# A change to a kernel

A Trainium2 kernel in raw Bass. Each change is traced through the code before it is run; then its result is given, and at the end why.

## The inputs

From the reference program:

~~~python
kernel_name = 'mk_sandwich_d1_jaxref_r8_4fcaf9'
~~~

The reference program's inputs, by name, type and shape:

~~~text
L0_attn_x: float32 [32, 256, 128]
L0_attn_in_proj_w: float32 [128, 512]
L0_attn_conv_w: float32 [256, 1, 3]
L0_attn_conv_b: float32 [256]
L0_attn_x_proj_w: float32 [256, 288]
L0_attn_dt_proj_w: float32 [256, 256]
L0_attn_dt_proj_b: float32 [256]
L0_attn_out_proj_w: float32 [256, 128]
L0_attn_A_log: float32 [256, 16]
L0_attn_D_param: float32 [256]
L0_ffn_gate_w: float32 [16, 128]
L0_ffn_Wg: float32 [16, 256, 128]
L0_ffn_Wu: float32 [16, 256, 128]
L0_ffn_Wd: float32 [16, 128, 256]
L0_ffn_Ws_g: float32 [256, 128]
L0_ffn_Ws_u: float32 [256, 128]
L0_ffn_Ws_d: float32 [128, 256]
~~~

## The kernel

This version passes the check below. Parts that the changes do not touch are left out, as marked.

~~~python
from contextlib import ExitStack
import numpy as np
import concourse.bass as bass
from concourse import mybir
F32 = mybir.dt.float32
BF16 = mybir.dt.bfloat16
ALU = mybir.AluOpType
ACT = mybir.ActivationFunctionType
AX = mybir.AxisListType
P = 128
EPS = 1e-5
LOG = "natural_log"
LOG_EXP = "natural_log_exp_and_others"
def build(nc, a, out):
    B, S, DM = a["x"].shape
    TOK = B * S
    TILES = TOK // P
    DI = a["w_z"].shape[1]
    H2 = DI // P
    NG = DI // 64
    NSP = 8
    PAIRS = B // 2
    N = 2 * S
    CH = N // P
    STEPS = H2 * 4
    ITEMS = 2 * STEPS
# ... lines 27 to 33 stand in the diff
        def sem(name, ctx=top):
            return ctx.enter_context(nc.semaphore(name))
        X = sb("X", [P, TILES, DM])
        ident = sb("ident", [P, P])
        stats = sb("stats", [P, TILES, 6])
        mv = sb("mv", [P, TILES, 2])
        lnv = sb("lnv", [P, TILES])
        rstd = sb("rstd", [P, TILES])
# ... lines 42 to 56 stand in the diff
            return ctx.enter_context(nc.sbuf_tensor(name, shape, dt))
        def sem(name):
            return ctx.enter_context(nc.semaphore(name))
        w_z = sb("w_z", [P, DI])
# ... lines 61 to 85 stand in the diff
        w_xdT = dup[:, 1, 1, 0, 0, :].rearrange("p (k n) -> p k n", k=2)
        w_dt = dup[:, 1, 1, 0, 1, :].rearrange("p (k n) -> p k n", k=2)
# ... lines 88 to 95 stand in the diff
        SMALL = 16 * len(small)
        x_in = [sem(f"x_in{i}") for i in range(4)]
        w_loaded = sem("w_loaded")
        conv_loaded = sem("conv_loaded")
        id_zero = sem("id_zero")
        id_ready = sem("id_ready")
# ... lines 102 to 104 left out
        decay_ready = sem("decay_ready")
        wc_ready = sem("wc_ready")
        skip_ready = sem("skip_ready")
        wp_ready = sem("wp_ready")
        wd_ready = sem("wd_ready")
        stats_ready = sem("stats_ready")
        mv_ready = sem("mv_ready")
        ln_ready = sem("ln_ready")
        rstd_ready = sem("rstd_ready")
# ... lines 114 to 125 stand in the diff
        mp_free = sem("mp_free")
# ... lines 127 to 143 stand in the diff
        BEFORE = (CONV0, CONV1, DELTA0, DELTA1, BC, Z0, Z1)
        before = BEFORE.index
        def place(n, stage):
            if is_at(n, 0):
                return 9 + stage - (stage > OUT)
            if is_at(n, PAIRS - 1):
                return 8 * n + 6
            return 8 * n + 8 + stage
        def over_pairs(eng, body):
            body(0, 0, 0, True, False)
            with eng.Fori(0, (PAIRS - 4) // 2) as j:
                body(2 * j + 1, 1, j, False, False)
                body(2 * j + 2, 0, j + 1, False, False)
            for n in range(PAIRS - 3, PAIRS):
# ... lines 158 to 167 stand in the diff
                if not (isinstance(no, int) and no == 0):
                    pe.wait_ge(mp_free, no)
                u = uz[:, 1 - par, 2:4, :]
                if stage in (CONV0, CONV1):
                    h = stage - CONV0
                    for tap in range(3):
                        last = nc.tensor.matmul(mp[:].rearrange("p (b t) -> p b t", b=2),
                                                w_conv[:, tap, h * P:(h + 1) * P],
                                                xhT[:, bass.ds(2 * m, 2), tap:tap + S], start=(tap == 0), stop=(tap == 2))
                elif stage in (Z0, Z1):
                    h = stage - Z0
                    last = nc.tensor.matmul(mp[:].rearrange("p (b t) -> p b t", b=2),
                                            w_z[:, h * P:(h + 1) * P],
                                            xhT[:, bass.ds(2 * m, 2), 1:S + 1], start=True, stop=True)
                elif stage in (DELTA0, DELTA1):
                    h = stage - DELTA0
                    pe.wait_ge(silu_done, m + 1)
                    for c in range(2):
                        last = nc.tensor.matmul(mp[:], w_delta[:, c, h * P:(h + 1) * P], u[:, c, :],
# ... lines 187 to 193 stand in the diff
                pe.wait_ge(gate_done, 2 * m + 2)
                for c in range(CH):
                    for h in range(H2):
                        last = nc.tensor.matmul(mp[:, c * DM:(c + 1) * DM], uz[:, par, h, c * P:(c + 1) * P],
                                                w_out[:, h, :], start=(h == 0), stop=(h == 1))
                last.then_inc(mp_ready, 1)
# ... lines 200 to 214 stand in the diff
                    if n >= 4:
                        pe.wait_ge(tp_free, n - 3)
                    for c in range(CH):
                        last = nc.tensor.transpose(tp[:, n % 4, c * P:(c + 1) * P], xh[:, n % 4, c, :], ident[:])
                    last.then_inc(tp_ready, 1)
            pe.wait_ge(id_ready, 1)
# ... lines 221 to 224 left out
            pe.wait_ge(tp_free, 1)
            project(CONV0, 0, 0, before(CONV0))
            project(CONV1, 0, 0, before(CONV1))
            for c in range(2):
                for r in range(2):
                    last = nc.tensor.matmul(wp[:, c, 0:DI], w_xdT[:, r, c * P:(c + 1) * P], w_dt[:, r, :],
                                            start=(r == 0), stop=(r == 1))
            last.then_inc(wp_ready, 1)
            pe.wait_ge(wd_ready, 1)
# ... lines 234 to 239 stand in the diff
            project(Z1, 0, 0, before(Z1))
            turn(3)
# ... lines 242 to 259 stand in the diff
                        sums(n, par, s - 1)
                    no = place(n, s)
                    if s == OUT:
                        if not first:
                            output(n - 1, 1 - par, no)
                    elif s in (CONV0, CONV1):
                        if not is_at(n, PAIRS - 2, PAIRS - 1):
                            project(s, n + 2, par, no)
                    elif not last:
# ... lines 269 to 296 stand in the diff
                    h = stage - CONV0
                    last = nc.scalar.activation(uz[:, 1 - par, 2 + h, :], mp[:], ACT.Identity, bias=conv_b[:, h:h + 1])
                elif stage in (Z0, Z1):
# ... lines 300 to 335 stand in the diff
                act.wait_ge(ln_ready, part + 1)
                nc.scalar.activation(rstd[:, t0:t1], lnv[:, t0:t1], ACT.Exp, scale=-0.5).then_inc(rstd_ready, 1)
            def turned(q):
                for n in range(QP * q, QP * q + QP):
                    act.wait_ge(tp_ready, n + 1)
                    nc.scalar.activation(xhT[:, 2 * n:2 * n + 2, 1:S + 1], tp[:, n % 4, :].rearrange("p (b t) -> p b t", b=2),
                                         ACT.Copy).then_inc(tp_free, 1)
            for tile, name in small:
                act.dma_start(tile, a[name]).then_inc(w_loaded, 16)
            act.dma_start(conv_rows, a["conv_w"].unsqueeze(0).broadcast_to([P, 3, DI])).then_inc(conv_loaded, 16)
            act.wait_ge(eps_ready, 1)
            inverse(0, 0, QT)
            act.wait_ge(decay_ready, 1)
            nc.scalar.activation(decay[:], decay[:], ACT.Exp).then_inc(exp_ready, 1)
# ... lines 350 to 353 left out
            act.wait_ge(mp_free, 2)
            nc.scalar.activation(uz[:, 1, 2:4, :], uz[:, 1, 2:4, :], ACT.Silu).then_inc(silu_done, 1)
            act.wait_ge(wp_ready, 1)
            nc.scalar.activation(w_delta[:], wp[:, :, 0:DI], ACT.Copy).then_inc(wd_ready, 1)
            nc.scalar.preload_act_table_set(LOG_EXP)
# ... lines 359 to 383 stand in the diff
                            act.wait_ge(mp_free, 8 * n + 6)
                            nc.scalar.activation(uz[:, par, 0:2, :], uz[:, par, 0:2, :], ACT.Silu).then_inc(silu_done, 1)
                        else:
                            evacuate(CONV1, n + 1, 1 - par, 8 if first else 8 * n + 7)
                            act.wait_ge(mp_free, 9 if first else 8 * n + 8)
                            nc.scalar.activation(uz[:, par, :, :], uz[:, par, :, :], ACT.Silu).then_inc(silu_done, 1)
                        nc.scalar.preload_act_table_set(LOG_EXP)
                    elif s == OUT + 1:
                        if not first:
                            evacuate(OUT, n - 1, 1 - par, no)
                    elif s == CONV0 + 1:
                        if not is_at(n, PAIRS - 2, PAIRS - 1):
                            evacuate(CONV0, n + 2, par, no)
# ... lines 397 to 440 stand in the diff
                    if i in (0, 8):
                        pool.wait_ge(dup_in[par][h], 64 * uses + 64)
                    if i == 0:
                        pool.wait_ge(b_in[par], 32 * uses + 32)
                    if i % 2 == 0 and not (first and i < RING):
                        pool.wait_ge(sum_done, STEPS * n + (i - RING) // 2 + 1)
# ... lines 447 to 473 stand in the diff
                    dve.wait_ge(silu_done, n + 2)
                nc.vector.tensor_tensor(uz[:, par, h, :], yp[:], uz[:, par, h, :], ALU.mult).then_inc(gate_done, 1)
            def statistics(t0, t1):
                for t in range(t0, t1):
                    nc.vector.bn_stats(stats[:, t, :], X[:, t, :]).then_inc(stats_ready, 1)
                for t in range(t0, t1):
                    dve.wait_ge(stats_ready, t + 1)
                    nc.vector.bn_aggr(mv[:, t, :], stats[:, t, :]).then_inc(mv_ready, 1)
            def norm(q):
                for n in range(QP * q, QP * q + QP):
                    if n >= 4:
                        dve.wait_ge(tp_ready, n - 3)
                    for c in range(CH):
                        t = CH * n + c
                        nc.vector.tensor_scalar(xh[:, n % 4, c, :], X[:, t, :], mv[:, t, 0:1], rstd[:, t:t + 1],
                                                ALU.subtract, ALU.mult).then_inc(xh_ready, 1)
            nc.vector.memset(eps[:], EPS).then_inc(eps_ready, 1)
            dve.wait_ge(x_in[0], 16)
            statistics(0, QT)
            dve.wait_ge(w_loaded, SMALL)
            nc.vector.tensor_scalar(decay[:], decay[:], 60.0, None, ALU.min).then_inc(decay_ready, 1)
            dve.wait_ge(conv_loaded, 16)
            nc.vector.tensor_tensor(w_conv[:], conv_rows, w_u.unsqueeze(1).broadcast_to([P, 3, DI]), ALU.mult
                                    ).then_inc(wc_ready, 1)
# ... lines 498 to 503 stand in the diff
            dve.wait_ge(exp_ready, 1)
            nc.vector.tensor_scalar(decay[:], decay[:], -1.0, None, ALU.mult).then_inc(decay_ready, 1)
            for i in range(1, 4):
                dve.wait_ge(x_in[i], 16)
# ... lines 508 to 572 stand in the diff
                sp.dma_start(X[:, i * QT:(i + 1) * QT, :], x_v[:, i * QT:(i + 1) * QT, :]).then_inc(x_in[i], 16)
            spread(0, 0, 0)
            spread(1, 1, 0)
            with sp.Fori(0, (PAIRS - 2) // 2) as j:
                spread(2 * j + 2, 0, j + 1)
                spread(2 * j + 3, 1, j + 1)
# ... lines 579 to 585 stand in the diff
    FH = F // P
    PAIRS, N, CH = B // 2, 2 * S, 2 * S // P
    GB = P // E
    GROUPS = B // GB
    SLOTS = E * CAP
    EG = SLOTS // P
    Y = O
    with ExitStack() as ctx:
        def sb(name, shape, dt=F32, c=ctx):
            return c.enter_context(nc.sbuf_tensor(name, shape, dt))
        def ps(name, shape, c):
            return c.enter_context(nc.psum_tensor(name, shape, F32))
        def sems(c, *names):
            return [c.enter_context(nc.semaphore(n)) for n in names]
# ... lines 600 to 616 left out
        with ExitStack() as c:
# ... lines 618 to 630 left out
            tp, lp, yp = ps("tp3", [P, N], c), ps("lp3", [P, N], c), ps("yp3", [P, N], c)
# ... lines 632 to 644 left out
            soft, exp_done, sc_ready, turned_s, found, taken, spread, expanded, w_expanded, sl_ready, sl_out = sems(
# ... lines 646 to 649 left out
            so_ready, mo_ready, lo_ready, ro_ready, on_ready = sems(c, "so_ready", "mo_ready", "lo_ready", "ro_ready", "on_ready")
            sx_ready, mx_ready, lx_ready, rx_ready, x_ready = sems(c, "sx_ready", "mx_ready", "lx_ready", "rx_ready", "x_ready")
# ... lines 652 to 662 left out
            def _(sp):
                for tile, name in ((gate_wT, "gate_wT"), (wsgT, "wsgT"), (wsuT, "wsuT"), (wsdT, "wsdT")):
                    sp.dma_start(tile[:], a[name]).then_inc(wf_loaded, 16)
            @block.gpsimd
            def _(pool):
                nc.gpsimd.memset(mask_e[:], 0.0).then_inc(ones_set, 1)
                nc.gpsimd.memset(mask_b[:], 1.0).then_inc(ones_set, 1)
                nc.gpsimd.iota(i_t[:], pattern=[[1, S]], base=0, channel_multiplier=0).then_inc(iota_ready, 1)
                nc.gpsimd.iota(i_p[:], pattern=[[P, 2]], base=0, channel_multiplier=1).then_inc(iota_ready, 1)
                pool.wait_ge(ones_set, 2)
                nc.gpsimd.affine_select(out=mask_b[:], in_=mask_b[:], compare_op=ALU.is_ge, fill=0.0, base=0,
                                        pattern=[[-E, GB]], channel_multiplier=1).then_inc(masks_ready, 1)
                pool.wait_ge(masks_ready, 1)
                nc.gpsimd.affine_select(out=mask_b[:], in_=mask_b[:], compare_op=ALU.is_ge, fill=0.0, base=E - 1,
                                        pattern=[[E, GB]], channel_multiplier=-1).then_inc(masks_ready, 1)
                for n in range(GB):
                    if n:
# ... lines 680 to 689 stand in the diff
                                            best[:, g].unsqueeze(1).broadcast_to([P, E, CAP]), ALU.mult).then_inc(w_expanded, 1)
            @block.scalar
            def _(act):
                def inverse(g, mvt, r, l, ready, l_ready, r_ready):
                    act.wait_ge(ready, 2 * g + 2)
                    nc.scalar.activation(lno[:, l, bass.ds(g * GT, GT)], mvt[:, bass.ds(g * GT, GT), 1], ACT.Ln,
                                         scale=1.0 / P, bias=eps[:, 0:1]).then_inc(l_ready, 1)
                    act.wait_ge(l_ready, g + 1)
                    nc.scalar.activation(r[:, bass.ds(g * GT, GT)], lno[:, l, bass.ds(g * GT, GT)], ACT.Exp,
                                         scale=-0.5).then_inc(r_ready, 1)
# ... lines 700 to 938 left out
        XG = sb("XG", [P, E, B, CAP])
# ... lines 940 to 957 left out
def is_at(n, *values):
    return isinstance(n, int) and n in values
def gather(nc, XG, normed, idx_x, pick_b, col_t, load_weights, k):
    E, B, CAP = XG.shape[1:]
    SLOTS, GB, DM = E * CAP, pick_b.shape[1], k["DM"]
    with ExitStack() as c:
        def sb(name, shape, dt=F32):
            return c.enter_context(nc.sbuf_tensor(name, shape, dt))
# ... lines 966 to 970 left out
        xp = c.enter_context(nc.psum_tensor("xp", [P, 2, SLOTS], F32))
# ... lines 972 to 1022 left out
            def middle(n, par):
                act.wait_ge(rest_ready, n + 1)
                if not is_at(n, 0, 1):
                    act.wait_ge(xp_ready, n - 1)
                nc.scalar.activation(x_lo[:, par:par + 1, 0], xt[:, bass.ds(n, 1)], ACT.Copy).then_inc(mid_ready, 1)
# ... lines 1028 to 1066 left out
            def low(n, par):
                pool.wait_ge(mid_ready, n + 1)
                nc.gpsimd.tensor_tensor(x_lo[:, par:par + 1, 1], xt[:, bass.ds(n, 1)], x_lo[:, par:par + 1, 0], ALU.subtract
                                        ).then_inc(low_ready, 1)
# ... lines 1071 to 1082 left out
def run_experts(nc, XG, XO, first_out, weights, w_in, load_weights):
    E, B, CAP = XG.shape[1:]
    wg, wu, wd = weights
    FH = wd.shape[2]
    CB = B // 2
    M = CB * CAP
    DM = wd.shape[3]
    BT = P // CAP
    EP = P // CAP
    with ExitStack() as c:
        def sb(name, shape):
            return c.enter_context(nc.sbuf_tensor(name, shape, F32))
# ... lines 1095 to 1097 left out
        dp = c.enter_context(nc.psum_tensor("dpx", [P, 2, M], F32))
# ... lines 1099 to 1182 left out
def scatter(nc, X, Y, made, row_t, slot_i, slot_w, eps, out_v, k):
    S, DM, TILES = k["S"], k["DM"], k["TILES"]
    B, EG = k["B"], len(made)
# ... lines 1186 to 1188 left out
    DE = EG // 2
    AE = EG - DE
    slot_ib, slot_wb = (v[:].rearrange("p e g b -> p e (g b)") for v in (slot_i, slot_w))
    with ExitStack() as c:
        def sb(name, shape):
            return c.enter_context(nc.sbuf_tensor(name, shape, F32))
# ... lines 1195 to 1198 left out
        mean, lnv, rstd, shift = [sb(n, [P, TILES]) for n in ("mean5", "lnv5", "rstd5", "shift5")]
        yp = c.enter_context(nc.psum_tensor("yss", [P, 2, 512], F32))
# ... lines 1201 to 1248 left out
        def _(dve):
            def places(n, par):
                if not is_at(n, 0, 1):
                    dve.wait_ge(yp_ready, n - 1)
                for e in range(DE):
                    ins = nc.vector.tensor_scalar(put[:, par, e, :], row_t[:], slot_ib[:, e, bass.ds(n, 1)],
# ... lines 1255 to 1287 left out
            def add(g):
# ... lines 1289 to 1325 left out
def lay_out(inputs):
    i = {n.removeprefix("L0_"): np.asarray(v) for n, v in inputs.items()}
    DI, E, F, D = i["attn_out_proj_w"].shape[0], *i["ffn_Wg"].shape
    def rows(w):
        return np.ascontiguousarray(w.reshape(-1, P, w.shape[1]).transpose(1, 0, 2))
    wx = i["attn_x_proj_w"]
    bc = np.concatenate([wx[:, DI + 16:DI + 32], wx[:, DI:DI + 16]], 1)
    return {
        "x": np.ascontiguousarray(i["attn_x"]),
        "w_u": np.ascontiguousarray(i["attn_in_proj_w"][:, 0:DI]),
        "w_z": np.ascontiguousarray(i["attn_in_proj_w"][:, DI:]),
        "conv_w": np.ascontiguousarray(i["attn_conv_w"][:, 0, :].T),
# ... lines 1338 to 1344 stand in the diff
        "dskip": np.ascontiguousarray(i["attn_D_param"].reshape(-1, P).T),
        "gate_wT": np.ascontiguousarray(i["ffn_gate_w"].T),
        "wgT": np.ascontiguousarray(i["ffn_Wg"].transpose(2, 0, 1)),
        "wuT": np.ascontiguousarray(i["ffn_Wu"].transpose(2, 0, 1)),
        "wdT": np.ascontiguousarray(i["ffn_Wd"].reshape(E, D, F // P, P).transpose(3, 0, 2, 1)),
# ... lines 1350 to 1353 left out
~~~

## The check

Each version is built for the chip and then run in the instruction-level simulator with its race detector on. The run must end, and the outputs must be finite and agree with the reference within bounds. A version can fail by a data race, a semaphore race, a deadlock, NaN or inf, wrong values, a read of memory that it has not written, or a refusal by the build. The simulator fills memory that was never written with NaN and refuses most reads of bytes that still belong to an earlier tile.

## Change 1, to the kernel above

~~~diff
--- before.py
+++ after.py
@@ -27,7 +27,7 @@
     SPI = 2
     x_v = a["x"].rearrange("b (c p) d -> p (b c) d", p=P)
     out_v = out.rearrange("b (c p) d -> p (b c) d", p=P)
-    b_rows = nc.dram_tensor("b_rows", (2, 16, N), F32, kind="Internal").ap()
+    bc_rows = nc.dram_tensor("bc_rows", (2, 32, N), F32, kind="Internal").ap()
     with ExitStack() as top:
         def sb(name, shape, dt=F32, ctx=top):
             return ctx.enter_context(nc.sbuf_tensor(name, shape, dt))
@@ -42,15 +42,17 @@
         eps = sb("eps", [P, 1])
         xhT = sb("xhT", [P, B, S + 2])
         O = xhT[:, :, 0:S].rearrange("p b (c d) -> p b c d", d=DM)
-        mamba(nc, a, X, xhT, O, ident, stats, mv, lnv, rstd, eps, x_v, b_rows,
+        x_back = [sem(f"x_back{i}") for i in range(2)]
+        mamba(nc, a, X, xhT, O, ident, stats, mv, lnv, rstd, eps, x_v, bc_rows, x_back,
               dict(B=B, S=S, DM=DM, TILES=TILES, DI=DI, H2=H2, NG=NG, NSP=NSP, PAIRS=PAIRS, N=N,
                    CH=CH, STEPS=STEPS, ITEMS=ITEMS, SPI=SPI))
-        experts(nc, a, X, O, xhT, ident, eps, out_v, dict(B=B, S=S, DM=DM, TILES=TILES))
-def mamba(nc, a, X, xhT, O, ident, stats, mv, lnv, rstd, eps, x_v, b_rows, k):
+        experts(nc, a, X, O, xhT, ident, eps, out_v, x_back, dict(B=B, S=S, DM=DM, TILES=TILES))
+def mamba(nc, a, X, xhT, O, ident, stats, mv, lnv, rstd, eps, x_v, bc_rows, x_back, k):
     B, S, DM, TILES, DI, H2, NG = (k[n] for n in ("B", "S", "DM", "TILES", "DI", "H2", "NG"))
     NSP, PAIRS, N, CH, STEPS, ITEMS, SPI = (
         k[n] for n in ("NSP", "PAIRS", "N", "CH", "STEPS", "ITEMS", "SPI"))
     RING = 8
+    LAG = 4
     SP1 = S + 2
     with ExitStack() as ctx:
         def sb(name, shape, dt=F32):
@@ -61,25 +63,26 @@
         w_conv = sb("w_conv", [P, 3, DI])
         conv_b = sb("conv_b", [P, H2])
         w_delta = sb("w_delta", [P, 2, DI])
-        w_bc = sb("w_bc", [P, 2, P])
+        w_bc = sb("w_bc", [P, 2, 32])
         dt_b = sb("dt_b", [P, H2])
         w_out = sb("w_out", [P, 2, DM])
         decay = sb("decay", [P, NG * NSP])
         dskip = sb("dskip", [P, H2])
+        neg_ident = sb("neg_ident", [P, P])
+        zeros = sb("zeros", [P, 2 * SPI, 1])
         skip_diag = sb("skip_diag", [P, H2, P])
         fold = sb("fold", [P, 64])
-        pick = sb("pick", [P, NSP, P], BF16)
         uz = sb("uz", [P, 2, 4, N])
         dd = sb("dd", [P, 2, H2, N])
-        relux, absx = dd[:, 0], dd[:, 1]
-        onep = sb("onep", [P, H2, N])
+        delta, absx = dd[:, 0], dd[:, 1]
+        relux = sb("relux", [P, H2, N])
+        logx = sb("logx", [P, H2, N])
         dup = sb("dup", [P, 2, 2, H2, 2, N])
-        bcf = sb("bcf", [P, N])
-        c3 = sb("c3", [P, 2, N], BF16)
+        bcf = sb("bcf", [32, N])
         b_dup = sb("b_dup", [P, 2, NSP, N])
+        c_dup = X[:].rearrange("p (k t) d -> p k (t d)", k=2).rearrange("p k (s n) -> p k s n", s=NSP)
         states = sb("states", [P, RING, SPI, N])
-        da = ctx.enter_context(nc.psum_tensor("da", [P, 2, SPI, N], F32))
-        cb = ctx.enter_context(nc.psum_tensor("cb", [P, SPI, N], F32))
+        da = ctx.enter_context(nc.psum_tensor("da", [P, 3, SPI, N], F32))
         yp = ctx.enter_context(nc.psum_tensor("yp", [P, N], F32))
         mp = ctx.enter_context(nc.psum_tensor("mp", [P, N], F32))
         xh = dup[:, 1, 0].rearrange("p h g (c d) -> p (h g) c d", d=DM)
@@ -88,8 +91,8 @@
         w_rest = dup[:, 1, 1, 1].rearrange("p g n -> p (g n)")
         w_u = w_rest[:, 0:DI]
         conv_rows = w_rest[:, DI:4 * DI].rearrange("p (k n) -> p k n", k=3)
-        tp = da[:].rearrange("p k s n -> p (k s) n")
-        wp = cb
+        tp = da[:, 0:2].rearrange("p k s n -> p (k s) n")
+        wp = da[:, 2]
         QT, QP = TILES // 4, PAIRS // 4
         small = [(w_u, "w_u"), (w_z[:], "w_z"), (conv_b[:], "conv_b"), (w_xdT, "w_xdT"), (w_dt, "w_dt"),
                  (w_bc[:], "w_bc"), (dt_b[:], "dt_b"), (w_out[:], "w_out"), (decay[:], "a_log"), (dskip[:], "dskip")]
@@ -114,12 +117,11 @@
         xh_ready = sem("xh_ready")
         tp_ready = sem("tp_ready")
         tp_free = sem("tp_free")
-        da_zeroed = sem("da_zeroed")
         da_ready = sem("da_ready")
         dbu_ready = sem("dbu_ready")
         scan_done = sem("scan_done")
-        hc_ready = sem("hc_ready")
-        cb_ready = sem("cb_ready")
+        hc_dve = sem("hc_dve")
+        hc_pool = sem("hc_pool")
         sum_done = sem("sum_done")
         gate_done = sem("gate_done")
         mp_ready = sem("mp_ready")
@@ -127,17 +129,15 @@
         silu_done = sem("silu_done")
         sp_exp = sem("sp_exp")
         sp_one = sem("sp_one")
-        sp_ready = sem("sp_ready")
+        sp_log = sem("sp_log")
         sp_lost = sem("sp_lost")
-        sp_fixed = sem("sp_fixed")
+        sp_sum = sem("sp_sum")
+        zeros_set = sem("zeros_set")
         delta_ready = sem("delta_ready")
-        du_ready = [sem(f"du_ready{h}") for h in range(H2)]
-        c_hi = sem("c_hi")
-        c_rest = sem("c_rest")
-        c_mid = sem("c_mid")
-        c3_ready = sem("c3_ready")
+        du_ready = sem("du_ready")
         rows_out = [sem(f"rows_out{i}") for i in range(2)]
         b_in = [sem(f"b_in{i}") for i in range(2)]
+        c_in = [sem(f"c_in{i}") for i in range(2)]
         dup_in = [[sem(f"dup_in{i}{h}") for h in range(H2)] for i in range(2)]
         block = ctx.enter_context(nc.Block())
         DELTA0, DELTA1, OUT, BC, Z0, Z1, CONV0, CONV1 = range(8)
@@ -158,10 +158,28 @@
                 body(n, n % 2, n // 2, False, n == PAIRS - 1)
         def item(i):
             return i // 8, SPI * (i % 8 // 2), i % 2
-        def factors_of(i, par):
-            return onep if i == 2 else da[:, (i - (i > 2) + par) % 2]
+        ON_POOL = (1, 4, 7, 10, 13)
+        POOL_C = len(ON_POOL)
+        DVE_C = ITEMS - POOL_C
+        BUFFER = (0, 1, 2, 0, 1, 2, 0, 2, 0, 2, 0, 1, 2, 0, 1, 2)
+        SOFT, SOFT_FIRST, BEFORE_SOFT, AFTER_SOFT = 1, 2, 4, 11
+        def on_pool(i):
+            return i in ON_POOL
+        def pool_c(n, i):
+            return POOL_C * n + sum(j <= i for j in ON_POOL)
+        def dve_c(n, i):
+            return DVE_C * n + i + 1 - sum(j <= i for j in ON_POOL)
+        def user_before(i):
+            j = i - 1
+            while BUFFER[j % ITEMS] != BUFFER[i]:
+                j -= 1
+            return j
+        def soft(m):
+            return da[:, SOFT_FIRST if is_at(m, 0) else SOFT]
         def first_columns(v):
-            return v.rearrange("p k (b t) -> p (k b) t", b=2)[:, :, 0:1]
+            return v.rearrange("p h (b t) -> p (h b) t", b=2)[:, :, 0:1]
+        def rows_count(m):
+            return before(BC) + 1 if is_at(m, 0) else 8 * m + 4
         @block.tensor
         def _(pe):
             def project(stage, m, par, no):
@@ -187,7 +205,7 @@
                                                 start=(c == 0), stop=(c == 1))
                 elif stage == BC:
                     for c in range(2):
-                        last = nc.tensor.matmul(mp[:], w_bc[:, c, :], u[:, c, :], start=(c == 0), stop=(c == 1))
+                        last = nc.tensor.matmul(mp[0:32, :], w_bc[:, c, :], u[:, c, :], start=(c == 0), stop=(c == 1))
                 last.then_inc(mp_ready, 1)
             def output(m, par, no):
                 pe.wait_ge(mp_free, no)
@@ -200,15 +218,26 @@
             def sums(m, par, step):
                 h, q = step // 4, step % 4
                 if q == 0:
-                    if not (isinstance(m, int) and m == 0 and h == 0):
+                    if not (is_at(m, 0) and h == 0):
                         pe.wait_ge(gate_done, 2 * m + h)
                     nc.tensor.matmul(yp[:], skip_diag[:, h, :], uz[:, 1 - par, 2 + h, :], start=True, stop=False,
                                      skip_group_check=True)
+                pe.wait_ge(hc_dve, dve_c(m, 2 * step + 1))
+                if on_pool(2 * step) or on_pool(2 * step + 1):
+                    pe.wait_ge(hc_pool, pool_c(m, 2 * step + 1))
                 for s in range(SPI):
                     for i in range(2):
                         last = nc.tensor.matmul(yp[64 * i:64 * i + 64, :], fold[:], states[:, (2 * step + i) % RING, s, :],
                                                 start=False, stop=(q == 3 and s == SPI - 1), skip_group_check=True)
                 last.then_inc(sum_done, 1)
+            def softplus(m):
+                pe.wait_ge(sp_lost, m + 1)
+                for h in range(H2):
+                    nc.tensor.matmul(soft(m)[:, h, :], neg_ident[:], logx[:, h, :], start=False, stop=False,
+                                     skip_group_check=True)
+                    last = nc.tensor.matmul(soft(m)[:, h, :], neg_ident[:], relux[:, h, :], start=False, stop=True,
+                                            skip_group_check=True)
+                last.then_inc(sp_sum, 1)
             def turn(q):
                 for n in range(QP * q, QP * q + QP):
                     pe.wait_ge(xh_ready, CH * (n + 1))
@@ -234,6 +263,8 @@
             project(DELTA0, 0, 0, before(DELTA0))
             project(DELTA1, 0, 0, before(DELTA1))
             project(BC, 0, 0, before(BC))
+            pe.wait_ge(skip_ready, H2 + 2)
+            softplus(0)
             turn(1)
             project(Z0, 0, 0, before(Z0))
             turn(2)
@@ -242,18 +273,8 @@
             for no, stage in enumerate((CONV0, CONV1)):
                 project(stage, 1, 1, len(BEFORE) + no)
             pe.wait_ge(tp_free, PAIRS)
-            pe.wait_ge(id_ready, 4)
-            pe.wait_ge(skip_ready, H2 + 1)
             def body(n, par, uses, first, last):
                 for s in range(STEPS):
-                    if not (first and s == 0):
-                        pe.wait_ge(hc_ready, ITEMS * n + 2 * s)
-                    if s == 0:
-                        pe.wait_ge(c3_ready, n + 1)
-                    for i in range(SPI):
-                        mm = nc.tensor.matmul(cb[:, i, :], pick[:, SPI * (s % 4) + i, :], c3[:, par, :],
-                                              start=True, stop=True)
-                    mm.then_inc(cb_ready, 1)
                     if s == 0 and not first:
                         sums(n - 1, 1 - par, STEPS - 1)
                     if s in (1, 2):
@@ -269,28 +290,39 @@
                         project(s, n + 1, 1 - par, no)
                     if s > 2:
                         sums(n, par, s - 1)
+                    if s == 3 and not last:
+                        softplus(n + 1)
             over_pairs(pe, body)
-            pe.wait_ge(hc_ready, ITEMS * PAIRS)
             sums(PAIRS - 1, (PAIRS - 1) % 2, STEPS - 1)
             output(PAIRS - 1, (PAIRS - 1) % 2, 8 * (PAIRS - 1) + 7)
         @block.scalar
         def _(act):
-            def decays(n, par, uses, first, i):
+            def free(n, i):
+                if on_pool(i):
+                    act.wait_ge(scan_done, ITEMS * n + i + 1)
+                else:
+                    act.wait_ge(hc_dve, dve_c(n, i))
+            def decays(n, par, uses, first, last, i):
                 h, s0, g = item(i)
-                factors = factors_of(i, par)
+                factors = da[:, BUFFER[i]]
                 if i in (0, 8):
                     act.wait_ge(dup_in[par][i // 8], 64 * uses + 64)
-                if i == 2:
-                    act.wait_ge(delta_ready, H2 * (n + 1))
-                elif not (first and i < 2):
-                    act.wait_ge(scan_done, ITEMS * n + i - 1 - (i in (3, 4)))
+                j = user_before(i)
+                if not (first and j < 0):
+                    if i == AFTER_SOFT and not last:
+                        act.wait_ge(du_ready, n + 2)
+                    elif j >= 0:
+                        free(n, j)
+                    else:
+                        free(n - 1, j + ITEMS)
+                if (first and j < 0) or i == AFTER_SOFT or not on_pool(j % ITEMS):
+                    nc.scalar.activation(first_columns(factors), zeros[:], ACT.Copy)
                 src = dup[:, par, 0, h, g, :].rearrange("p (b t) -> p b t", b=2)
                 for s in range(SPI):
                     col = (2 * h + g) * NSP + s0 + s
-                    last = nc.scalar.activation(
-                        factors[:, s, :].rearrange("p (b t) -> p b t", b=2)[:, :, 1:S], src[:, :, 1:S],
-                        ACT.Exp, scale=decay[:, col:col + 1])
-                last.then_inc(da_ready, 1)
+                    ins = nc.scalar.activation(factors[:, s, :].rearrange("p (b t) -> p b t", b=2)[:, :, 1:S], src[:, :, 1:S],
+                                               ACT.Exp, scale=decay[:, col:col + 1])
+                ins.then_inc(da_ready, 1)
             def evacuate(stage, m, par, no):
                 act.wait_ge(mp_ready, no + 1)
                 if stage in (CONV0, CONV1):
@@ -300,36 +332,30 @@
                     last = nc.scalar.activation(uz[:, par, stage - Z0, :], mp[:], ACT.Copy)
                 elif stage in (DELTA0, DELTA1):
                     h = stage - DELTA0
-                    if stage == DELTA0 and not is_at(m, 0):
-                        act.wait_ge(delta_ready, H2 * m)
                     nc.scalar.activation(absx[:, h, :], mp[:], ACT.Abs, bias=dt_b[:, h:h + 1])
                     last = nc.scalar.activation(relux[:, h, :], mp[:], ACT.Relu, bias=dt_b[:, h:h + 1])
                 elif stage == OUT:
                     last = nc.scalar.activation(O[:, bass.ds(2 * m, 2)], mp[:].rearrange("p (b c d) -> p b c d", b=2, d=DM),
                                                 ACT.Copy)
                 last.then_inc(mp_free, 1)
-            def softplus(m, no):
+            def negative_exp(m, no):
                 act.wait_ge(mp_free, no + 1)
                 nc.scalar.activation(absx, absx, ACT.Exp, scale=-1.0).then_inc(sp_exp, 1)
+            def log(m):
+                if not is_at(m, 0):
+                    free(m - 1, BEFORE_SOFT)
                 act.wait_ge(sp_exp, m + 1)
-                nc.scalar.activation(onep[:], absx, ACT.Identity, bias=1.0).then_inc(sp_one, 1)
-            def log(m):
-                act.wait_ge(sp_lost, m + 1)
-                nc.scalar.activation(onep[:], onep[:], ACT.Ln).then_inc(sp_ready, 1)
+                nc.scalar.activation(soft(m), absx, ACT.Identity, bias=1.0).then_inc(sp_one, 1)
+                act.wait_ge(sp_one, m + 1)
+                nc.scalar.activation(logx[:], soft(m), ACT.Ln).then_inc(sp_log, 1)
+            def softplus(m):
+                act.wait_ge(sp_sum, m + 1)
+                nc.scalar.activation(delta, soft(m), ACT.Copy, scale=-1.0).then_inc(delta_ready, 1)
             def parts(m, par, uses, no):
                 act.wait_ge(mp_ready, no + 1)
-                if not (isinstance(m, int) and m == 0):
-                    act.wait_ge(c3_ready, m)
+                if not is_at(m, 0):
                     act.wait_ge(rows_out[1 - par], 16 * (uses + par))
-                    if not (isinstance(m, int) and m == 1):
-                        act.wait_ge(cb_ready, STEPS * (m - 1))
-                nc.scalar.activation(bcf[:], mp[:], ACT.Copy)
-                nc.scalar.activation(c3[:, par, :], mp[:], ACT.Copy).then_inc(c_hi, 1)
-                act.wait_ge(c_hi, m + 1)
-                act.sem_inc(mp_free, 1)
-            def middle(m, par):
-                act.wait_ge(c_rest, m + 1)
-                nc.scalar.activation(c3[64:P, par, :], bcf[64:P, :], ACT.Copy).then_inc(c_mid, 1)
+                nc.scalar.activation(bcf[:], mp[0:32, :], ACT.Copy).then_inc(mp_free, 1)
             def inverse(part, t0, t1):
                 act.wait_ge(mv_ready, t1)
                 nc.scalar.activation(lnv[:, t0:t1], mv[:, t0:t1, 1], ACT.Ln, bias=eps[:, 0:1]).then_inc(ln_ready, 1)
@@ -359,25 +385,26 @@
             inverse(1, QT, TILES)
             evacuate(DELTA0, 0, 0, before(DELTA0))
             evacuate(DELTA1, 0, 0, before(DELTA1))
-            softplus(0, before(DELTA1))
+            negative_exp(0, before(DELTA1))
             log(0)
             parts(0, 0, 0, before(BC))
-            middle(0, 0)
+            softplus(0)
             turned(1)
             evacuate(Z0, 0, 0, before(Z0))
             turned(2)
             evacuate(Z1, 0, 0, before(Z1))
             turned(3)
             evacuate(CONV0, 1, 1, len(BEFORE))
-            act.wait_ge(da_zeroed, 1)
+            act.wait_ge(tp_free, PAIRS)
             act.wait_ge(decay_ready, 2)
+            act.wait_ge(zeros_set, 1)
             def body(n, par, uses, first, last):
                 nxt = uses + par if not isinstance(n, int) else (n + 1) // 2
-                if not first:
-                    nc.scalar.preload_act_table_set(LOG_EXP)
                 for s in range(STEPS):
-                    for i in ((0, 2, 1), (3,))[s] if s < 2 else (2 * s, 2 * s + 1):
-                        decays(n, par, uses, first, i)
+                    for i in (2 * s, 2 * s + 1):
+                        decays(n, par, uses, first, last, i)
+                        if i == 6 and not last:
+                            log(n + 1)
                     no = place(n, s - 1)
                     if s == 0:
                         if last:
@@ -397,44 +424,33 @@
                     elif last:
                         pass
                     elif s == BC + 1:
-                        log(n + 1)
+                        softplus(n + 1)
                         parts(n + 1, 1 - par, nxt, no)
                     else:
                         if s == DELTA0 + 1:
                             act.wait_ge(dup_in[par][1], 64 * uses + 64)
                         evacuate(s - 1, n + 1, 1 - par, no)
                         if s == DELTA1 + 1:
-                            softplus(n + 1, no)
-                        if s == Z0 + 1:
-                            middle(n + 1, 1 - par)
+                            negative_exp(n + 1, no)
             over_pairs(act, body)
             evacuate(OUT, PAIRS - 1, (PAIRS - 1) % 2, 8 * (PAIRS - 1) + 7)
             act.wait_ge(mp_free, 8 * (PAIRS - 1) + 8)
         @block.gpsimd
         def _(pool):
-            def delta(m, par):
-                pool.wait_ge(sp_ready, m + 1)
-                pool.wait_ge(sp_fixed, m + 1)
-                pool.wait_ge(silu_done, m + 1)
-                for h in range(H2):
-                    nc.gpsimd.tensor_tensor(dd[:, 0, h], dd[:, 0, h], onep[:, h], ALU.add).then_inc(delta_ready, 1)
-                    pool.wait_ge(delta_ready, H2 * m + h + 1)
-                    nc.gpsimd.tensor_tensor(dd[:, 1, h], dd[:, 0, h], uz[:, 1 - par, 2 + h, :], ALU.mult).then_inc(du_ready[h], 1)
+            def times_c(n, par, uses, i):
+                s0 = item(i)[1]
+                if i == ON_POOL[0]:
+                    pool.wait_ge(c_in[par], 32 * uses + 32)
+                pool.wait_ge(scan_done, ITEMS * n + i + 1)
+                nc.gpsimd.tensor_tensor(states[:, i % RING], states[:, i % RING], c_dup[:, par, s0:s0 + SPI, :], ALU.mult
+                                        ).then_inc(hc_pool, 1)
             nc.gpsimd.memset(ident[:], 0.0).then_inc(id_zero, 1)
-            nc.gpsimd.memset(pick[:], 0.0).then_inc(id_zero, 1)
-            pool.wait_ge(id_zero, 2)
+            pool.wait_ge(id_zero, 1)
             nc.gpsimd.affine_select(out=ident[:], in_=ident[:], compare_op=ALU.not_equal, fill=1.0,
                                     base=0, pattern=[[-1, P]], channel_multiplier=1).then_inc(id_ready, 1)
             nc.gpsimd.memset(xhT[:, :, 0:1], 0.0).then_inc(pads_ready, 1)
             nc.gpsimd.memset(xhT[:, :, SP1 - 1:SP1], 0.0).then_inc(pads_ready, 1)
-            v = pick[:].rearrange("p s (h j) -> p s h j", h=2)
-            for n, off in enumerate((0, 64, 96)):
-                if n:
-                    pool.wait_ge(id_ready, n + 1)
-                nc.gpsimd.affine_select(out=v, in_=v, compare_op=ALU.not_equal, fill=1.0, base=-off,
-                                        pattern=[[-1, NSP], [-NSP, 2], [0, 64]],
-                                        channel_multiplier=1).then_inc(id_ready, 1)
-            delta(0, 0)
+            nc.gpsimd.memset(zeros[:], 0.0).then_inc(zeros_set, 1)
             def body(n, par, uses, first, last):
                 for i in range(ITEMS):
                     h, s0, g = item(i)
@@ -447,27 +463,29 @@
                     nc.gpsimd.tensor_tensor(states[:, i % RING], b_dup[:, par, s0:s0 + SPI, :],
                                             dup[:, par, 1, h, g, :].unsqueeze(1).broadcast_to([P, SPI, N]),
                                             ALU.mult).then_inc(dbu_ready, 1)
-                    if i == 11 and not last:
-                        delta(n + 1, 1 - par)
+                    if on_pool((i - LAG) % ITEMS):
+                        if i >= LAG:
+                            times_c(n, par, uses, i - LAG)
+                        elif not first:
+                            times_c(n - 1, 1 - par, 0, i - LAG + ITEMS)
             over_pairs(pool, body)
+            for i in ON_POOL:
+                if i >= ITEMS - LAG:
+                    times_c(PAIRS - 1, (PAIRS - 1) % 2, 0, i)
         @block.vector
         def _(dve):
-            def softplus(m):
-                dve.wait_ge(sp_one, m + 1)
-                nc.vector.scalar_tensor_tensor(absx, onep[:], -1.0, absx, ALU.add, ALU.subtract).then_inc(sp_lost, 1)
-                dve.wait_ge(sp_lost, m + 1)
-                nc.vector.tensor_tensor(relux, relux, absx, ALU.subtract).then_inc(sp_fixed, 1)
-            def split(m, par):
-                dve.wait_ge(c_hi, m + 1)
-                nc.vector.tensor_tensor(bcf[64:P, :], bcf[64:P, :], c3[64:P, par, :], ALU.subtract).then_inc(c_rest, 1)
-            def low(m, par):
-                dve.wait_ge(c_mid, m + 1)
-                nc.vector.tensor_tensor(c3[96:P, par, :], bcf[96:P, :], c3[96:P, par, :], ALU.subtract).then_inc(c3_ready, 1)
-            def times_c(n, i):
+            def times_c(n, par, i):
+                s0 = item(i)[1]
                 dve.wait_ge(scan_done, ITEMS * n + i + 1)
-                if i % 2 == 0:
-                    dve.wait_ge(cb_ready, STEPS * n + i // 2 + 1)
-                nc.vector.tensor_tensor(states[:, i % RING], states[:, i % RING], cb[:], ALU.mult).then_inc(hc_ready, 1)
+                nc.vector.tensor_tensor(states[:, i % RING], da[:, BUFFER[i]], c_dup[:, par, s0:s0 + SPI, :], ALU.mult
+                                        ).then_inc(hc_dve, 1)
+            def lost(m):
+                dve.wait_ge(sp_log, m + 1)
+                nc.vector.scalar_tensor_tensor(soft(m), soft(m), -1.0, absx, ALU.add, ALU.subtract).then_inc(sp_lost, 1)
+            def inputs(m, par):
+                dve.wait_ge(delta_ready, m + 1)
+                nc.vector.scalar_tensor_tensor(dd[:, 1], soft(m), -1.0, uz[:, 1 - par, 2:4, :], ALU.mult, ALU.mult
+                                               ).then_inc(du_ready, 1)
             def gate(n, par, h):
                 dve.wait_ge(sum_done, STEPS * n + 4 * h + 4)
                 if h == 0:
@@ -498,6 +516,7 @@
             dve.wait_ge(id_ready, 1)
             for h in range(H2):
                 nc.vector.tensor_scalar(skip_diag[:, h, :], ident[:], dskip[:, h:h + 1], None, ALU.mult).then_inc(skip_ready, 1)
+            nc.vector.tensor_scalar(neg_ident[:], ident[:], -1.0, None, ALU.mult).then_inc(skip_ready, 1)
             nc.vector.tensor_tensor(fold[:], ident[:, 0:64], ident[:, 64:P], ALU.add).then_inc(skip_ready, 1)
             dve.wait_ge(rstd_ready, 1)
             norm(0)
@@ -508,65 +527,68 @@
                 statistics(i * QT, (i + 1) * QT)
             dve.wait_ge(rstd_ready, 2)
             norm(1)
-            softplus(0)
-            split(0, 0)
-            low(0, 0)
+            lost(0)
+            inputs(0, 0)
             norm(2)
             norm(3)
-            dve.wait_ge(tp_free, PAIRS)
-            nc.vector.memset(first_columns(da[:].rearrange("p k s n -> p (k s) n")), 0.0).then_inc(da_zeroed, 1)
-            dve.wait_ge(da_zeroed, 1)
             def body(n, par, uses, first, last):
                 for i in range(ITEMS):
+                    ring, factors = states[:, i % RING], da[:, BUFFER[i]]
+                    dve.wait_ge(da_ready, ITEMS * n + i + 1)
+                    dve.wait_ge(dbu_ready, ITEMS * n + i + 1)
+                    to = ring if on_pool(i) else factors
+                    nc.vector.tensor_tensor_scan(to.rearrange("p s t -> p (s t)"), factors.rearrange("p s t -> p (s t)"),
+                                                 ring.rearrange("p s t -> p (s t)"),
+                                                 0.0, ALU.mult, ALU.add).then_inc(scan_done, 1)
+                    if i == 0 and not first:
+                        times_c(n - 1, 1 - par, ITEMS - 1)
                     if i == 1:
-                        dve.wait_ge(delta_ready, H2 * (n + 1))
-                        nc.vector.memset(first_columns(onep[:]), 0.0).then_inc(da_zeroed, 1)
-                    if i == 2:
-                        dve.wait_ge(da_zeroed, n + 2)
-                    dve.wait_ge(da_ready, ITEMS * n + i + 1 + (i == 1))
-                    dve.wait_ge(dbu_ready, ITEMS * n + i + 1)
-                    nc.vector.tensor_tensor_scan(states[:, i % RING].rearrange("p s t -> p (s t)"),
-                                                 factors_of(i, par)[:].rearrange("p s t -> p (s t)"),
-                                                 states[:, i % RING].rearrange("p s t -> p (s t)"),
-                                                 0.0, ALU.mult, ALU.add).then_inc(scan_done, 1)
-                    if i:
-                        times_c(n, i - 1)
-                    elif not first:
-                        times_c(n - 1, ITEMS - 1)
-                    if i == 2 and not first:
+                        dve.wait_ge(c_in[par], 32 * uses + 32)
+                    if i and not on_pool(i - 1):
+                        times_c(n, par, i - 1)
+                    if i == 3 and not first:
                         gate(n - 1, 1 - par, 1)
-                    if i == 10:
+                    if i == 6 and not last:
+                        lost(n + 1)
+                    if i == 9 and not last:
+                        inputs(n + 1, 1 - par)
+                    if i == 11:
                         gate(n, par, 0)
-                    if i == 5 and not last:
-                        softplus(n + 1)
-                    if i == 10 and not last:
-                        split(n + 1, 1 - par)
-                    if i == 12 and not last:
-                        low(n + 1, 1 - par)
             over_pairs(dve, body)
-            times_c(PAIRS - 1, ITEMS - 1)
+            times_c(PAIRS - 1, (PAIRS - 1) % 2, ITEMS - 1)
             gate(PAIRS - 1, (PAIRS - 1) % 2, 1)
             dve.wait_ge(gate_done, 2 * PAIRS)
         @block.sync
         def _(sp):
             def spread(m, par, uses):
-                sp.wait_ge(c_hi, m + 1)
-                if not (isinstance(m, int) and m < 2):
-                    sp.wait_ge(b_in[par], 32 * uses)
-                    sp.wait_ge(dbu_ready, ITEMS * (m - 1))
-                    sp.wait_ge(da_ready, ITEMS * (m - 1))
-                sp.dma_start(b_rows[par], bcf[16:32, :]).then_inc(rows_out[par], 16)
-                sp.wait_ge(rows_out[par], 16 * uses + 16)
-                for sh in range(2):
-                    sp.dma_start(b_dup[64 * sh:64 * sh + 64, par],
-                                 b_rows[par, NSP * sh:NSP * sh + NSP, :].unsqueeze(0).broadcast_to([64, NSP, N])
-                                 ).then_inc(b_in[par], 16)
-                for h in range(H2):
-                    sp.wait_ge(du_ready[h], m + 1)
+                rows = bc_rows[par].rearrange("(k s) n -> k s n", k=4)
+                def broadcast(dst, first, arrived):
+                    for sh in range(2):
+                        sp.dma_start(dst[64 * sh:64 * sh + 64], rows[first + sh].unsqueeze(0).broadcast_to([64, NSP, N])
+                                     ).then_inc(arrived, 16)
+                def channels(h):
                     for g in range(2):
                         for sh in range(2):
                             sp.dma_start(dup[64 * sh:64 * sh + 64, par, :, h, g, :],
                                          dd[64 * g:64 * g + 64, :, h]).then_inc(dup_in[par][h], 16)
+                if not is_at(m, 0, 1):
+                    sp.wait_ge(b_in[par], 32 * uses)
+                    sp.wait_ge(c_in[par], 32 * uses)
+                    sp.wait_ge(dbu_ready, ITEMS * m - ITEMS)
+                    sp.wait_ge(da_ready, ITEMS * m - ITEMS)
+                sp.wait_ge(mp_free, rows_count(m))
+                sp.dma_start(bc_rows[par], bcf[:]).then_inc(rows_out[par], 16)
+                sp.wait_ge(rows_out[par], 16 * uses + 16)
+                broadcast(b_dup[:, par], 2, b_in[par])
+                sp.wait_ge(du_ready, m + 1)
+                channels(0)
+                if is_at(m, 0, 1):
+                    sp.wait_ge(xh_ready, TILES // 2 * (m + 1))
+                else:
+                    sp.wait_ge(hc_pool, POOL_C * (m - 1))
+                    sp.wait_ge(hc_dve, DVE_C * m - DVE_C)
+                broadcast(c_dup[:, par], 0, c_in[par])
+                channels(1)
             for i in range(4):
                 if i == 1:
                     sp.wait_ge(w_loaded, SMALL)
@@ -579,7 +601,13 @@
             for i in range(2):
                 sp.wait_ge(rows_out[i], 16 * PAIRS // 2)
                 sp.wait_ge(b_in[i], 32 * PAIRS // 2)
-def experts(nc, a, X, O, xhT, ident, eps, out_v, k):
+                sp.wait_ge(c_in[i], 32 * PAIRS // 2)
+            for i in range(2):
+                half = slice(i * TILES // 2, (i + 1) * TILES // 2)
+                sp.wait_ge(hc_dve, DVE_C * (PAIRS - 1 + i))
+                sp.wait_ge(hc_pool, POOL_C * (PAIRS - 1 + i))
+                sp.dma_start(X[:, half, :], x_v[:, half, :]).then_inc(x_back[i], 16)
+def experts(nc, a, X, O, xhT, ident, eps, out_v, x_back, k):
     B, S, DM, TILES = (k[n] for n in ("B", "S", "DM", "TILES"))
     E, F = a["wgT"].shape[1:]
     CAP = int(S * 2.0 / E)
@@ -680,10 +708,12 @@
                         pool.wait_ge(masks_ready, n + 2)
                     nc.gpsimd.affine_select(out=mask_e[:], in_=mask_e[:], compare_op=ALU.not_equal, fill=1.0,
                                             base=-E * n, pattern=[[-1, E]], channel_multiplier=1).then_inc(masks_ready, 1)
-                with pool.Fori(0, PAIRS) as n:
-                    pool.wait_ge(on_ready, CH * n + CH)
-                    gx = X[:, bass.ds(CH * n, CH), :].rearrange("p (b c) d -> p b c d", c=2)
-                    nc.gpsimd.tensor_tensor(gx, gx, O[:, bass.ds(2 * n, 2)], ALU.add).then_inc(x_ready, 1)
+                for half in range(2):
+                    pool.wait_ge(x_back[half], 16)
+                    with pool.Fori(half * PAIRS // 2, (half + 1) * PAIRS // 2) as n:
+                        pool.wait_ge(on_ready, CH * n + CH)
+                        gx = X[:, bass.ds(CH * n, CH), :].rearrange("p (b c) d -> p b c d", c=2)
+                        nc.gpsimd.tensor_tensor(gx, gx, O[:, bass.ds(2 * n, 2)], ALU.add).then_inc(x_ready, 1)
                 for g in range(GROUPS):
                     pool.wait_ge(found, GROUPS * (CAP // 8 - 1) + g + 1)
                     nc.gpsimd.tensor_tensor(w_x[:, g].rearrange("p (e c) -> p e c", e=E), me,
@@ -1338,7 +1368,7 @@
         "conv_b": np.ascontiguousarray(i["attn_conv_b"].reshape(-1, P).T),
         "w_xdT": rows(wx[:, 0:DI].T),
         "w_dt": rows(i["attn_dt_proj_w"]),
-        "w_bc": rows(np.concatenate([bc] * 4, 1)),
+        "w_bc": rows(bc),
         "dt_b": np.ascontiguousarray(i["attn_dt_proj_b"].reshape(-1, P).T),
         "w_out": rows(i["attn_out_proj_w"]),
         "a_log": np.ascontiguousarray(i["attn_A_log"].reshape(DI // 64, 64, 2, 8).transpose(2, 1, 0, 3).reshape(P, -1)),
~~~

### Trace

1. Hunks, in order.
   - DRAM `b_rows` becomes `bc_rows` (2, 32, N). Semaphores `x_back` are added, and `LAG = 4`.
   - SBUF: `w_bc` shrinks, `neg_ident`, `zeros` and `logx` are new, `relux` becomes its own tensor, `bcf` has 32 rows, and `c_dup` is a view of `X`. `pick`, `c3` and `onep` go.
   - PSUM: `da` has three buffers and `cb` goes. `tp = da[:, 0:2]`, `wp = da[:, 2]`.
   - Semaphores: `hc_dve`, `hc_pool`, `sp_log`, `sp_sum`, `zeros_set`, one `du_ready`, `c_in`.
   - Tables `ON_POOL` and `BUFFER`, with counting helpers.
   - PE: softplus is summed in PSUM, and `sums` waits per product engine.
   - ACT: `free`, zeroed first columns, the log path. Pool and DVE share `times_c`. SP spreads C and reloads X. The expert stage waits `x_back`.

2. Sizes. `conv_rows` fills `w_rest` (1024 columns) to 4·DI, so DI=256, H2=2, N=512, STEPS=8, ITEMS=16. The `c_dup` view needs TILES/2·128 = 8·512, so TILES=64, PAIRS=16. PSUM: `da` takes 3·2 banks, `yp` 1, `mp` 1, which is 8 of 8. SBUF per partition: +8192 (`relux`, `logx`) −4096 (`onep`) −2048 (`pick`) −2048 (`c3`) −768 (`w_bc`) +512 +16 = −240 bytes. The total shrinks.

3. Buffer order. `BUFFER` never repeats on neighbours, 15 to 0 included. Buffer 1 serves items 1, 4, 11, 14, leaving 5..10 for the softplus. `user_before(11)` is 4. `log(m)` runs after decays 6 and calls `free(m - 1, 4)`. Item 4 is on Pool, so `scan_done` at 16n+5 suffices: that scan writes `ring`, not `factors`. Item 11 waits `du_ready` at n+2, which `inputs(n+1)` increments after its last read of `soft`.

4. Do the first columns hold zero at every scan? Items 0, 1, 2 of pair 0 have j<0 and write `zeros[:]`. Items 4, 9, 13, and item 0 of later pairs, skip it; their predecessors 1, 7, 10, 13 are all in `ON_POOL`, so the scan left `factors` alone. Item 11 is forced. All others follow an in-place scan and are rewritten. Both shapes are [P,4,1].

5. Pair 0, item 2 takes buffer 2 with no `free`, yet `soft(0)` lives there. Can it be overwritten early? Item 0 waits `dup_in[0][0]` at 64, and those DMAs follow `sp.wait_ge(du_ready, m + 1)`. Every reader of `soft(0)` is done. Items 0 and 1 lie where `tp` was, behind `act.wait_ge(tp_free, PAIRS)`.

6. Accumulation with `start=False` onto DVE data. The Trainium skill's PSUM page says such a matmul adds where the written bit is set and overwrites where it is clear, and that DVE writes do not touch bits. The `wp` matmuls cover only columns 0:256 of banks 4 and 5, so bits on 256:512 are clear for `soft(0)`. What is lost? The first matmul there, −`logx`, overwrites the term (1+e)−1−e, and the second adds −`relux`. Only a rounding residue near 6e-8 is dropped. Banks 2 and 3 hold transposes before m=1, and clear bits there have the same effect; from m=2 all bits are set. The sum is −softplus either way, finite and within rounding.

7. Operands. `lost`, `inputs`, the scan and the DVE `times_c` each take one PSUM input and one SBUF input, fp32. Pool touches only SBUF. `soft` passes ACT, DVE, PE, ACT, DVE through `sp_log`, `sp_lost`, `sp_sum`, `delta_ready`, with no overlap in a bank. `inputs` multiplies by −1, giving softplus·u; `delta` uses `scale=-1.0`. The removed `silu_done` wait is implied, since the delta projections waited it upstream of `delta_ready`.

8. Reuse of `dd`. `absx` for n+1 is written at s=1 after `dup_in[par][1]` reaches 64·uses+64; `delta` at s=4 is later. `relux` and `logx` are read by PE before `sp_sum`, which ACT has already waited for the older pair.

9. Counts. `hc_dve`: 11 per pair, item 15 incremented at the next pair's i=0, so `dve_c(n,15)` = 11(n+1) holds in order. `hc_pool`: item 13 is multiplied at the next pair's i=1, or in the epilogue for pair 15. Step 3 wants items 6, 7: `pool_c(n,7)`=5n+3, done at Pool i=11. No cycle: Pool i=10 waits only step 1 and i=12 only step 2.

10. A cycle around softplus? ACT gives decays 6, then log; DVE i=6 scans and runs `lost`; PE s=3 projects BC and adds; ACT s=4 runs decays 8 and 9, needing item 6's product (DVE i=7) and scan 7; then `softplus`; then DVE i=9 `inputs`; then decays 10 and 11. PE s=3 needs the OUT evacuation, which ACT does at its own s=3, after `output` at PE s=2 and the gate at DVE i=3. That gate needs step 7 of the older pair, done at PE s=0. PE s=7 waits Pool's next i=1, which needs `spread(n+1)`, fed by `du_ready` from i=9, and step 4 sums from s=5. All advance. Prologue: `lost(0)` follows norm(1), whose `tp_ready` comes from turn(0); PE `softplus(0)` stands before turn(1) and needs nothing later.

11. `c_dup` over `X`. m=0 waits `xh_ready` 32, the norm of tiles 0..31; m=1 waits 64. Later m waits 5(m−1) and 11(m−1), all products of pair m−2. Pool waits `c_in` at item 1 and DVE before item 0's product. Rows 0:16 of `bc` are C and 16:32 are B, so `first` 0 and 2 match the host layout.

12. `bcf`: `rows_count` is 5 for m=0, then 8m+4; `place` gives 11 at n=0, so 12 after BC. `parts` waits `rows_out[1 - par]` for pair m−1. The DRAM half waits both `b_in` and `c_in` at 32·uses.

13. Reload of X: 11·15 and 5·15 cover pair 14 for half 0, 16 covers pair 15; `c_in` reached 256 first. Pool waits `x_back[half]` before each half's add. Other expert readers of X are left out; the printed add increments `x_ready`.

14. Constants: `id_ready` now totals 1, DVE waits 1; `skip_ready` totals 4 and PE waits H2+2 before using `neg_ident` and, later, `fold`. The table preload removed at the body's head follows the one after Silu, so LOG_EXP stays selected for the next Exp.

15. No fault was found. The riskiest access is the PE accumulation onto DVE-written `soft` with mixed written bits; it is closed by the order `sp_lost`, `sp_sum` and by the seed being a mere rounding residue. Next is C data laid over `X`, closed by `xh_ready` and `x_back`. The forecast is a pass.

Verdict before the run: it passes the check (chance of passing: 83 in 100).

### Result

The version passed the check. It also gave the right result on a Trainium2 chip.

## Why change 1 passed

A near version produced NaN or inf:

~~~text
NonfiniteError: dt.float32@dup_set:[[8192, 128], [1, 512]]_scaled_and_biased has 128 nonfinite elements, 0.1953125%
~~~

From that version to this one (the hunks that bear on the fault; 3 others are left out):

~~~diff
--- before.py
+++ after.py
@@ -12,5 +12,4 @@
 LOG = "natural_log"
 LOG_EXP = "natural_log_exp_and_others"
-FAR = 3e38
 def build(nc, a, out):
     B, S, DM = a["x"].shape
@@ -71,4 +70,5 @@
         dskip = sb("dskip", [P, H2])
         neg_ident = sb("neg_ident", [P, P])
+        zeros = sb("zeros", [P, 2 * SPI, 1])
         skip_diag = sb("skip_diag", [P, H2, P])
         fold = sb("fold", [P, 64])
@@ -179,6 +179,4 @@
         def first_columns(v):
             return v.rearrange("p h (b t) -> p (h b) t", b=2)[:, :, 0:1]
-        def later_columns(v):
-            return v.rearrange("p h (b t) -> p (h b) t", b=2)[:, :, 1:S]
         def rows_count(m):
             return before(BC) + 1 if is_at(m, 0) else 8 * m + 4
@@ -312,12 +310,17 @@
                 j = user_before(i)
                 if not (first and j < 0):
-                    m, j = (n, j) if j >= 0 else (n - 1, j + ITEMS)
                     if i == AFTER_SOFT and not last:
                         act.wait_ge(du_ready, n + 2)
+                    elif j >= 0:
+                        free(n, j)
                     else:
-                        free(m, j)
+                        free(n - 1, j + ITEMS)
+                if (first and j < 0) or i == AFTER_SOFT or not on_pool(j % ITEMS):
+                    nc.scalar.activation(first_columns(factors), zeros[:], ACT.Copy)
+                src = dup[:, par, 0, h, g, :].rearrange("p (b t) -> p b t", b=2)
                 for s in range(SPI):
                     col = (2 * h + g) * NSP + s0 + s
-                    ins = nc.scalar.activation(factors[:, s, :], dup[:, par, 0, h, g, :], ACT.Exp, scale=decay[:, col:col + 1])
+                    ins = nc.scalar.activation(factors[:, s, :].rearrange("p (b t) -> p b t", b=2)[:, :, 1:S], src[:, :, 1:S],
+                                               ACT.Exp, scale=decay[:, col:col + 1])
                 ins.then_inc(da_ready, 1)
             def evacuate(stage, m, par, no):
@@ -348,5 +351,5 @@
             def softplus(m):
                 act.wait_ge(sp_sum, m + 1)
-                nc.scalar.activation(later_columns(delta), later_columns(soft(m)), ACT.Copy, scale=-1.0).then_inc(delta_ready, 1)
+                nc.scalar.activation(delta, soft(m), ACT.Copy, scale=-1.0).then_inc(delta_ready, 1)
             def parts(m, par, uses, no):
                 act.wait_ge(mp_ready, no + 1)
@@ -395,4 +398,5 @@
             act.wait_ge(tp_free, PAIRS)
             act.wait_ge(decay_ready, 2)
+            act.wait_ge(zeros_set, 1)
             def body(n, par, uses, first, last):
                 nxt = uses + par if not isinstance(n, int) else (n + 1) // 2
@@ -447,5 +451,5 @@
             nc.gpsimd.memset(xhT[:, :, 0:1], 0.0).then_inc(pads_ready, 1)
             nc.gpsimd.memset(xhT[:, :, SP1 - 1:SP1], 0.0).then_inc(pads_ready, 1)
-            nc.gpsimd.memset(first_columns(delta), FAR).then_inc(far_set, 1)
+            nc.gpsimd.memset(zeros[:], 0.0).then_inc(zeros_set, 1)
             def body(n, par, uses, first, last):
                 for i in range(ITEMS):
@@ -506,5 +510,5 @@
             statistics(0, QT)
             dve.wait_ge(w_loaded, SMALL)
-            nc.vector.tensor_scalar(decay[:], decay[:], 60.0, -80.0, ALU.min, ALU.max).then_inc(decay_ready, 1)
+            nc.vector.tensor_scalar(decay[:], decay[:], 60.0, None, ALU.min).then_inc(decay_ready, 1)
             dve.wait_ge(conv_loaded, 16)
             nc.vector.tensor_tensor(w_conv[:], conv_rows, w_u.unsqueeze(1).broadcast_to([P, 3, DI]), ALU.mult
~~~

The scan multiplies by `factors`, so the first column of each sequence must be exactly zero; otherwise state leaks between sequences. This version writes the zero directly: `nc.scalar.activation(first_columns(factors), zeros[:], ACT.Copy)`, and the `Exp` covers only `[:, :, 1:S]`. Items 0, 4, 9 and 13 may skip the copy because items 13, 1, 7 and 10 scan into `ring`, leaving the zeros intact; item 11 is forced, since the softplus overwrote its buffer.

The near version made the zero indirectly. It put `FAR = 3e38` into the first columns of `delta`, kept it there through `later_columns`, and ran `Exp` with `scale=decay[:, col:col + 1]` over the whole row. The fp32 maximum is about 3.4e38, so the product overflows to -inf wherever the decay's magnitude exceeds about 1.13. The clamp `60.0, -80.0` acts before the `Exp` that makes the decay, so it does not prevent that.

The message fits: `_scaled_and_biased` is the value before the function. 128 of 128·512 elements is 0.1953125%, likely two first columns on 64 partitions with the larger decays.

The deciding rule, that this intermediate must be finite, comes from the message. The Trainium skill's ScalarE page has exp turn -Inf into 0, so a chip would likely return the wanted zero there (not run).

The trace in hindsight. The forecast was right. Step 4 decided it: its predecessor list, recounted from `BUFFER`, holds, with items 4, 9, 13 and later 0 following 1, 7, 10, 13. The -240 bytes, eight PSUM banks, `pool_c(n,7)`=5n+3 and `rows_count` 12 for m=1 all recount; the message's 8192 and 512 agree with H2=2 and N=512, which step 2 inferred from slices. Step 4 showed the zeros present but did not ask whether any scaled operand of the `Exp` could overflow; with `src[:, :, 1:S]` no huge sentinel reaches it. Step 6's lost rounding residue is settled as within bounds, in the simulator and on the chip. Step 13 leaves other expert readers of `X` unseen; the pass covers them in these runs.

To carry over. When a change needs an exact zero factor from `Exp`, check whether it writes the zero or feeds a huge sentinel through a per-partition scale: the product can overflow before the function, and the checker rejects that intermediate even if exp would give 0.
